# A change to a kernel

A Trainium2 kernel in raw Bass. Each change is traced through the code before it is run; then its result is given, and at the end why.

## The inputs

The reference program's inputs, by name, type and shape:

~~~text
x: float32 [16, 112, 112, 96]
L0_conv_qkv_w: float32 [96, 288]
L0_conv_qkv_b: float32 [288]
L0_conv_proj_w: float32 [96, 96]
L0_conv_proj_b: float32 [96]
L0_conv_rel_bias: float32 [169, 3]
L0_conv_ln1_g: float32 [96]
L0_conv_ln1_b: float32 [96]
L0_conv_ln2_g: float32 [96]
L0_conv_ln2_b: float32 [96]
L0_conv_fc1_w: float32 [96, 384]
L0_conv_fc1_b: float32 [384]
L0_conv_fc2_w: float32 [384, 96]
L0_conv_fc2_b: float32 [96]
L1_conv_dw_kernel: float32 [3, 3, 1, 96]
L1_conv_dw_bias: float32 [96]
L1_conv_pw_kernel: float32 [1, 1, 96, 96]
L1_conv_pw_bias: float32 [96]
L1_conv_gamma: float32 [96]
L1_conv_beta: float32 [96]
L1_conv_moving_mean: float32 [96]
L1_conv_moving_var: float32 [96]
~~~

## The kernel

This version passes the check below. Parts that the changes do not touch are left out, as marked.

~~~python
from contextlib import ExitStack
import numpy as np
import concourse.bass as bass
from concourse import mybir
ALU = mybir.AluOpType
ACT = mybir.ActivationFunctionType
F32 = mybir.dt.float32
AX_X = mybir.AxisListType.X
WS, SHIFT = 7, 3
NT = WS * WS
HW, C, HEADS = 112, 96, 3
HD = C // HEADS
NWIN = HW // WS
TOK = WS * HW
PT_ = WS * NWIN
HALF = TOK // 2
HID = 4 * C
MC = HID // 128
PAIRS = NWIN // 2
GROUPS = [(0, 3), (3, 3), (6, 2)]
HEAD_ORDER = ((0, 1, 2), (2, 0, 1))
HALVES = ((0, 4), (4, 3))
SCALE = float(HD) ** -0.5
LN_EPS, BN_EPS = 1e-4, 1e-3
MASKED = -100.0
MAP_W = HW + 2
AREA = 10
AREAS = 5
TOP_ROWS, LOW_ROWS = 5, 2
LOOP_FIRST = 6
KEYS = 4 * 16
UNROLL = 4
def swin_conv_kernel(nc, x, qkv_w, qkv_b, proj_w, proj_b, rel_bias_rt, ln1_g, ln1_b, ln2_g, ln2_b,
                     fc1_w, fc1_b, fc2_w, fc2_b, dw_kernel, dw_bias, pw_kernel, pw_bias, gamma, beta,
                     moving_mean, moving_var, eye, rolled_eye, mask, head_blocks, out):
    B = x.shape[0]
    NS = B * NWIN
    LOOPS = (NS - 3 - LOOP_FIRST) // UNROLL
    x_chunks = x.rearrange("b h (c j) f -> (b h c) (j f)", j=WS)
    out_rows = out.rearrange("b h w f -> (b h) w f")
    def nth(strip, tiles, tile):
        if isinstance(strip, int) and strip > NS - 1:
            return tiles * NS
        return tiles * strip + tile + 1
    def wait(eng, sem, count):
        if isinstance(count, int) and count <= 0:
            return
        eng.wait_ge(sem, count)
    def has(strip):
        return not isinstance(strip, int) or 0 <= strip < NS
    def start(value, most):
        if isinstance(value, int):
            return value
        return nc.s_assert_within(value, 0, most,
                                  skip_runtime_bounds_check_because="it follows from the strip's number")
    def steps(eng, step, first=-2):
        for t in range(first, LOOP_FIRST):
            step(t, t % UNROLL)
        with eng.Fori(0, LOOPS) as it:
            for u in range(UNROLL):
                step(it * UNROLL + (LOOP_FIRST + u), (LOOP_FIRST + u) % UNROLL)
        for t in range(LOOP_FIRST + UNROLL * LOOPS, NS + 4):
            step(t, t % UNROLL)
    def is_zero(value, period):
        return 1 - (value + period - 1) // period
    def area_of_strip(s):
        k = s % NWIN
        own = k % 2 + (k + 1) // NWIN + is_zero(s % (2 * NWIN), 2 * NWIN) * 3 \
            + is_zero((s + NWIN) % (2 * NWIN), 2 * NWIN) * 4
        return own * AREA
    def area_below_strip(s):
        k = (s + 1) % NWIN
        below = k % 2 + (k + 1) // NWIN + is_zero((s + 1) % (2 * NWIN), 2 * NWIN) * 4 \
            + is_zero((s + 1 + NWIN) % (2 * NWIN), 2 * NWIN) * 3
        return below * AREA
    with ExitStack() as ctx:
        def sb(name, *shape):
            return ctx.enter_context(nc.sbuf_tensor(name, list(shape), F32))
        def sem(name):
            return ctx.enter_context(nc.semaphore(name))
# ... lines 81 to 88 left out
        wpw = sb("wpw", C + 1, C)
# ... lines 90 to 94 left out
        x_in = sb("x_in", PT_, 4, WS, C)
        xn = sb("xn", PT_, WS, C)
        x1 = sb("x1", PT_, WS, C)
        x1n = sb("x1n", PT_, WS, C)
# ... lines 99 to 103 left out
        prob = sb("prob", 128, PAIRS * HEADS, 64)
        vbd = sb("vbd", 128, 2, NWIN * C + HD)
        probT = sb("probT", 128, 4, 3, 128)
        attnT = sb("attnT", C + 1, NT, NWIN)
        x1T = sb("x1T", C, TOK)
        hT = sb("hT", 128, MC, TOK)
        acc = sb("acc", C + 1, WS, HW)
        ymap = sb("ymap", C, AREAS * AREA, MAP_W)
        smax = sb("smax", 128, PAIRS * HEADS)
        ssum = sb("ssum", 128, PAIRS * HEADS)
        srec = sb("srec", 128, PAIRS * HEADS)
        ln = [{name: sb(f"{name}{i}", PT_, *shape) for name, shape in
               (("stats", (WS, 6)), ("sum", (WS,)), ("diff", (WS,)), ("dev", (WS,)), ("between", (WS,)),
                ("within", (WS,)), ("minus_mean", (WS,)), ("var_eps", (WS,)), ("rstd", (WS,)),
                ("offset", (WS,)))} for i in (1, 2)]
        bank = [ctx.enter_context(nc.psum_tensor(f"bank{i}", [128, 512], F32)) for i in range(8)]
# ... lines 120 to 125 left out
        xt_psum, q_psum, k_psum, v_psum = sem("xt_psum"), sem("q_psum"), sem("k_psum"), sem("v_psum")
        s_psum, pt_psum, o_psum, proj_psum = sem("s_psum"), sem("pt_psum"), sem("o_psum"), sem("proj_psum")
        x1t_psum, h_psum, y_psum, yt_psum = sem("x1t_psum"), sem("h_psum"), sem("y_psum"), sem("yt_psum")
        pw_psum = sem("pw_psum")
        xt_ready, q_ready, k_copied, exp_done = sem("xt_ready"), sem("q_ready"), sem("k_copied"), sem("exp_done")
        pt_ready, o_ready, x1t_ready = sem("pt_ready"), sem("o_ready"), sem("x1t_ready")
        h_ready, ymap_ready, out_ready = sem("h_ready"), sem("ymap_ready"), sem("out_ready")
        xn_ready, x1n_ready = sem("xn_ready"), sem("x1n_ready")
        s_biased, max_ready, sum_done, rec_ready = sem("s_biased"), sem("max_ready"), sem("sum_done"), sem("rec_ready")
        v_ready, y_ready, x1_ready = sem("v_ready"), sem("y_ready"), sem("x1_ready")
        stats_done = [sem("stats1_done"), sem("stats2_done")]
        parts_done = [sem("parts1_done"), sem("parts2_done")]
        halves_done = [sem("halves1_done"), sem("halves2_done")]
        ln_ready = [sem("ln1_ready"), sem("ln2_ready")]
        top_done, low_done = sem("top_done"), sem("low_done")
        shifted, p_ready = sem("shifted"), sem("p_ready")
        rstd_done = [sem("rstd1_done"), sem("rstd2_done")]
        scale_ready = [sem("scale1_ready"), sem("scale2_ready")]
        bias0 = hT[:, 0, 0:HEADS * NT]
        maskt = hT[:, 1, 0:4 * NT].rearrange("p (a b m) -> p a b m", a=2, b=2)
        pw_raw = hT[0:C, 2, 0:C]
        qkv_raw = hT[0:C, 2, C:4 * C]
        proj_row = hT[0:1, 2, 4 * C:5 * C]
        w1_raw = x1T[:, 0:HID]
        rows = x1[0:1].rearrange("p j f -> p (j f)")
# ... lines 151 to 156 left out
        def _(sp):
# ... lines 158 to 167 left out
            for dst, src in const:
                sp.dma_start(dst, src).then_inc(const_loaded, 16)
            for dst, src in ((proj_b_row, proj_b), (pw_b_row, pw_bias), (gamma_row, gamma), (beta_row, beta),
                             (mean_row, moving_mean), (var_row, moving_var)):
                sp.dma_start(dst, src.rearrange("(u f) -> u f", u=1)).then_inc(rows_loaded, 16)
            def load(t, phase):
                s = t + 3
                if not has(s):
                    return
                slot = (phase + 3) % UNROLL
                wait(sp, x1_ready, nth(t - 1, 2, 1))
                image, k = s // NWIN, s % NWIN
                first = (image * HW + k * WS + SHIFT) * NWIN
# ... lines 181 to 185 left out
            def spread_keys(t):
                if not has(t + 1):
                    return
                wait(sp, s_psum, nth(t, 3, 2))
                wait(sp, k_copied, nth(t + 1, 2, 1))
                for h, part in ((0, 1), (1, 2), (2, 0), (2, 3)):
                    hp = slice(h * HD, (h + 1) * HD)
                    sp.dma_start(kbd[hp, part, :], kT[hp, :]).then_inc(k_ready, 16)
            def store(t, phase):
                i = t - 4
                if not has(i):
                    return
                slot = phase % 2
                wait(sp, out_ready, nth(i, 2, 1))
                image, k = i // NWIN, (i + 1) % NWIN
                top = image * HW + k * WS + 2
                low = image * HW + (k + 1) % NWIN * WS
                for row, at, n in ((top, 0, TOP_ROWS), (low, TOP_ROWS, LOW_ROWS)):
                    sp.dma_start(out_rows[bass.ds(start(row, B * HW - n), n)].rearrange("r w f -> w r f"),
                                 o_tile[:, slot, at:at + n]).then_inc(out_stored[slot], 16)
            def step(t, phase):
                load(t, phase)
                spread_keys(t)
                store(t, phase)
# ... lines 210 to 229 left out
        def _(pe):
# ... lines 231 to 244 left out
            def scores(t):
                if not has(t):
                    return
                wait(pe, q_ready, nth(t, 2, 1))
                wait(pe, k_ready, KEYS * nth(t, 1, 0))
                for g, (first, n) in enumerate(GROUPS):
                    if g == 0:
                        wait(pe, xt_ready, nth(t + 1, 2, 1))
                    elif g == 1:
                        wait(pe, y_ready, nth(t - 2, 2, 1))
                    else:
                        wait(pe, ymap_ready, nth(t - 2, 2, 1))
                    for p in range(n):
                        for side in range(2):
                            w = 2 * (first + p) + side
                            mm = pe.matmul(bank[g][64 * side:64 * side + 64, p * HEADS * NT:(p + 1) * HEADS * NT],
                                           qT[:, w * NT:w * NT + 64],
                                           kbd[:, 1 - (first + p) % 2:4 - (first + p) % 2, w * NT:(w + 1) * NT],
                                           start=True, stop=True)
                    mm.then_inc(s_psum, 1)
            def queries_keys(t):
                if not has(t + 1):
                    return
                wait(pe, xt_ready, nth(t + 1, 2, 1))
                for u in range(2):
                    if u == 0:
                        wait(pe, pt_ready, nth(t - 1, 4, 1))
                    else:
                        wait(pe, ymap_ready, nth(t - 2, 2, 0))
                    pe.matmul(bank[3 + u][0:C, 0:HALF], wqkv[:, 0:C], xT[:, 8 * u:8 * u + 8, 0, 0:NT],
                              start=True, stop=True).then_inc(q_psum, 1)
                for u in range(2):
                    if u == 0:
                        wait(pe, x1_ready, nth(t - 1, 2, 0))
                    else:
                        wait(pe, o_ready, nth(t - 1, 2, 1))
                    pe.matmul(bank[5 + u][0:C, 0:HALF], wqkv[:, C:2 * C], xT[:, 8 * u:8 * u + 8, 0, 0:NT],
                              start=True, stop=True).then_inc(k_psum, 1)
            def values(t):
                if not has(t + 1):
                    return
                for i in range(4):
                    if i < 2:
                        wait(pe, s_biased, nth(t, 3, i + 1))
                    else:
                        wait(pe, q_ready, nth(t + 1, 2, i - 2))
                    for j in range(4):
                        w = 4 * i + j
                        mm = pe.matmul(bank[1 + i][:, j * C:(j + 1) * C], xT[:, w], wqkv[:, 2 * C:3 * C],
                                       start=True, stop=True)
                    mm.then_inc(v_psum, 1)
            def turn_x1(t):
                if not has(t - 1):
                    return
                wait(pe, x1n_ready, nth(t - 1, 1, 0))
                for i, (js, b) in enumerate(((range(0, 4), 7), (range(4, 7), 0))):
                    if i == 0:
                        wait(pe, x1_ready, nth(t - 1, 2, 1))
                        wait(pe, out_ready, nth(t - 4, 2, 0))
                    else:
                        wait(pe, s_biased, nth(t, 3, 0))
                        wait(pe, out_ready, nth(t - 4, 2, 1))
                    for a, j in enumerate(js):
                        mm = pe.transpose(bank[b][0:C, a * PT_:(a + 1) * PT_], x1n[:, j, :], ident[0:PT_, 0:PT_])
                    mm.then_inc(x1t_psum, 1)
            def mlp(t):
                if not has(t - 1):
                    return
                for i in range(2 * MC):
                    half, m = i // MC, i % MC
                    first, n = ((0, 4), (4, 3))[half]
                    if m == 0:
                        wait(pe, x1t_ready, nth(t - 1, 2, half))
                    if i < 2:
                        wait(pe, k_copied, nth(t + 1, 2, i))
                    elif i == 2:
                        wait(pe, x1t_ready, nth(t - 1, 2, 0))
                    else:
                        wait(pe, h_ready, nth(t - 1, 6, i - 3))
                    pe.matmul(bank[5 + i % 3][:, 0:n * PT_], w1[:, m * 128:(m + 1) * 128],
                              x1T[:, first * PT_:(first + n) * PT_], start=True, stop=True).then_inc(h_psum, 1)
                for half, (first, n) in enumerate(((0, 4), (4, 3))):
                    wait(pe, h_ready, nth(t - 1, 6, 3 * half + 2))
                    if half == 0:
                        wait(pe, x1t_ready, nth(t - 1, 2, 1))
                    else:
                        wait(pe, v_ready, nth(t + 1, 4, 0))
                    for a in range(n):
                        j = first + a
                        for m in range(MC):
                            mm = pe.matmul(bank[half][0:PT_, a * C:(a + 1) * C], hT[:, m, j * PT_:(j + 1) * PT_],
                                           w2[:, m, :], start=(m == 0), stop=(m == MC - 1))
                    mm.then_inc(y_psum, 1)
            def turn_probs(t, d):
                wait(pe, p_ready, nth(t, 3, (2 * d + 1) // 3))
                if d < 3:
                    wait(pe, v_ready, nth(t + 1, 4, d + 1))
                else:
                    wait(pe, pt_ready, nth(t, 4, 0))
                b = bank[(2, 3, 4, 2)[d]]
                for i, slot in enumerate((0, 4, 2)):
                    mm = pe.transpose(b[:, i * 128:(i + 1) * 128], prob[:, 6 * d + slot:6 * d + slot + 2, :], ident[:])
                mm.then_inc(pt_psum, 1)
            def weigh_values(t, phase, d):
                if d == 0:
                    wait(pe, v_ready, nth(t, 4, 3))
                    wait(pe, h_ready, nth(t - 1, 6, 3))
                if d == 2:
# ... lines 353 to 363 left out
                if d % 2:
                    mm.then_inc(o_psum, 1)
            def attend(t, phase):
                if not has(t):
                    return
                turn_probs(t, 0)
                turn_probs(t, 1)
                turn_probs(t, 2)
                weigh_values(t, phase, 0)
                turn_probs(t, 3)
                for d in range(1, 4):
                    weigh_values(t, phase, d)
            def turn_x(t):
                if not has(t + 2):
                    return
                wait(pe, xn_ready, nth(t + 2, 1, 0))
                for i, (js, perm, b) in enumerate(((range(3, 7), ident[0:PT_, 0:PT_], 7),
                                                   (range(0, 3), roll[:], 0))):
                    if i == 0:
                        wait(pe, h_ready, nth(t - 1, 6, 5))
                    else:
                        wait(pe, y_ready, nth(t - 1, 2, 0))
                    for a, j in enumerate(js):
                        mm = pe.transpose(bank[b][0:C, a * PT_:(a + 1) * PT_], xn[:, j, :], perm)
                    mm.then_inc(xt_psum, 1)
            def pointwise(t):
                if not has(t - 4):
                    return
                wait(pe, top_done, nth(t - 4, 9, 8))
                wait(pe, low_done, nth(t - 4, 9, 8))
                for i, ((first, n), b) in enumerate(zip(HALVES, (7, 0))):
                    if i == 0:
                        wait(pe, x1_ready, nth(t - 1, 2, 1))
                    else:
                        wait(pe, s_biased, nth(t, 3, 0))
                    wait(pe, out_ready, nth(t - 5, 2, i))
                    for a in range(n):
                        mm = pe.matmul(bank[b][0:HW, a * C:(a + 1) * C], acc[:, first + a, :], wpw[:],
                                       start=True, stop=True)
                    mm.then_inc(pw_psum, 1)
            def turn_y(t):
                if not has(t - 1):
                    return
                for i, (first, n, b) in enumerate(((0, 4, 4), (4, 3, 2))):
                    wait(pe, y_ready, nth(t - 1, 2, i))
                    wait(pe, pt_ready, nth(t, 4, i + 2))
                    for a in range(n):
                        mm = pe.transpose(bank[b][0:C, a * PT_:(a + 1) * PT_], x1[:, first + a, :],
                                          ident[0:PT_, 0:PT_])
                    mm.then_inc(yt_psum, 1)
            def project(t):
                if not has(t):
                    return
                wait(pe, o_ready, nth(t, 2, 1))
                for i, (first, n, b) in enumerate(((0, 4, 5), (4, 3, 7))):
                    if i == 1:
                        wait(pe, xt_ready, nth(t + 2, 2, 0))
                    for a in range(n):
                        j = first + a
                        col = j - SHIFT if j >= SHIFT else j - SHIFT + WS
                        mm = pe.matmul(bank[b][0:PT_, a * C:(a + 1) * C],
                                       attnT[:, col * WS:(col + 1) * WS, :], wproj[:],
                                       start=True, stop=True)
                    mm.then_inc(proj_psum, 1)
            def step(t, phase):
                scores(t)
                queries_keys(t)
                pointwise(t)
                values(t)
                turn_x1(t)
                mlp(t)
                attend(t, phase)
                turn_x(t)
                turn_y(t)
                project(t)
            steps(pe, step)
        @block.scalar
        def _(act):
            act.wait_ge(dve_set, 14)
            act.wait_ge(pool_cleared, 2)
            def exps(t, g):
                if not has(t):
                    return
                first, n = GROUPS[g]
                wait(act, shifted, nth(t, 3, g))
                p = prob[:, HEADS * first:HEADS * (first + n), 0:NT]
                act.activation(p, p, ACT.Exp).then_inc(exp_done, 1)
            def queries_keys(t):
                if not has(t + 1):
                    return
                wait(act, s_psum, nth(t, 3, 2))
                for u in range(2):
                    wait(act, q_psum, nth(t + 1, 2, u))
                    act.activation(qT[:, u * HALF:(u + 1) * HALF], bank[3 + u][0:C, 0:HALF], ACT.Identity,
                                   bias=bqkv[:, 0:1], scale=SCALE).then_inc(q_ready, 1)
                wait(act, k_ready, KEYS * nth(t, 1, 0))
                for u in range(2):
                    wait(act, k_psum, nth(t + 1, 2, u))
                    act.activation(kT[:, u * HALF:(u + 1) * HALF], bank[5 + u][0:C, 0:HALF], ACT.Identity,
                                   bias=bqkv[:, 1:2]).then_inc(k_copied, 1)
            def outputs(t, phase):
                if not has(t - 4):
                    return
                slot = phase % 2
                wait(act, out_stored[slot], 32 * ((t - 4) // 2))
                for i, ((first, n), b) in enumerate(zip(HALVES, (7, 0))):
                    wait(act, pw_psum, nth(t - 4, 2, i))
                    act.copy(o_tile[:, slot, first:first + n],
                             bank[b][0:HW, 0:n * C].rearrange("p (r f) -> p r f", r=n)).then_inc(out_ready, 1)
            def normalise(which, s, dst, src, ready):
                b = ln[which]
                wait(act, scale_ready[which], nth(s, 1, 0))
                for j in range(WS):
                    last = act.activation(dst[:, j], src[:, j], ACT.Identity, bias=b["offset"][:, j:j + 1],
                                          scale=b["rstd"][:, j:j + 1])
                last.then_inc(ready, 1)
            def x1_turned(t):
                if not has(t - 1):
                    return
                wait(act, h_psum, nth(t - 2, 6, 5))
                for i, (first, n, b) in enumerate(((0, 4, 7), (4, 3, 0))):
                    wait(act, x1t_psum, nth(t - 1, 2, i))
                    act.copy(x1T[:, first * PT_:(first + n) * PT_], bank[b][0:C, 0:n * PT_]).then_inc(x1t_ready, 1)
            def gelus(t):
                if not has(t - 1):
                    return
                wait(act, y_psum, nth(t - 2, 2, 1))
                for i in range(2 * MC):
                    half, m = i // MC, i % MC
                    first, n = ((0, 4), (4, 3))[half]
                    wait(act, h_psum, nth(t - 1, 6, i))
                    act.activation(hT[:, m, first * PT_:(first + n) * PT_], bank[5 + i % 3][:, 0:n * PT_],
                                   ACT.Gelu_apprx_tanh, bias=bfc1[:, m:m + 1]).then_inc(h_ready, 1)
            def probs_turned(t):
                if not has(t):
                    return
                wait(act, o_psum, nth(t - 1, 2, 1))
                for d in range(4):
                    wait(act, pt_psum, nth(t, 4, d))
                    act.copy(probT[:, d].rearrange("p i n -> p (i n)"), bank[(2, 3, 4, 2)[d]][:, 0:384])\
                        .then_inc(pt_ready, 1)
            def attention_out(t):
# ... lines 506 to 509 left out
                for u in range(2):
# ... lines 511 to 516 left out
                    if u == 1:
                        last = act.copy(dst[:, 0, far:], src[:, 7, far:])
                    last.then_inc(o_ready, 1)
            def x_turned(t):
                if not has(t + 2):
                    return
                wait(act, v_psum, nth(t + 1, 4, 3))
                for i, (first, n, b) in enumerate(((0, 4, 7), (4, 3, 0))):
                    wait(act, xt_psum, nth(t + 2, 2, i))
                    src = bank[b][0:C, 0:n * PT_].rearrange("p (n w) -> p n w", w=NWIN)
                    src = src.unsqueeze(1).broadcast_to([C, 2, n * WS, NWIN])
                    dst = xT[:].rearrange("p w d n -> p d n w")[:, :, first * WS:(first + n) * WS, :]
                    act.copy(dst, src).then_inc(xt_ready, 1)
            def into_map(t, phase):
                if not has(t - 1):
# ... lines 532 to 541 left out
                for i, ((first, n), b) in enumerate(zip(HALVES, (4, 2))):
                    wait(act, yt_psum, nth(s, 2, i))
                    src = bank[b][0:C, 0:n * PT_].rearrange("p (j r c) -> p j r c", j=n, r=WS)
                    for r0, nr, row in parts:
                        dst = ymap[:, bass.ds(start(row, AREAS * AREA - nr), nr), 1:1 + HW].rearrange("p r (c j) -> p j r c", j=WS)
                        last = act.activation(dst[:, first:first + n], src[:, :, r0:r0 + nr, :], ACT.Relu,
                                              bias=cols[:, 4:5])
                    last.then_inc(ymap_ready, 1)
            def step(t, phase):
                queries_keys(t)
                outputs(t, phase)
                if has(t - 1):
                    wait(act, x1t_psum, nth(t - 2, 2, 1))
                    normalise(1, t - 1, x1n, x1, x1n_ready)
                exps(t, 0)
                exps(t, 1)
                x1_turned(t)
                exps(t, 2)
                gelus(t)
                if has(t + 2):
                    wait(act, xt_psum, nth(t + 1, 2, 1))
                    normalise(0, t + 2, xn, x_in[:, (phase + 2) % UNROLL], xn_ready)
                probs_turned(t)
                attention_out(t)
                x_turned(t)
                into_map(t, phase)
            steps(act, step)
        @block.vector
        def _(dve):
# ... lines 571 to 575 left out
            dve.wait_ge(pe_set, 1)
            dve.tensor_tensor(bfc1[:], bank[1][:, 0:MC], bfc1[:], ALU.add).then_inc(dve_set, 1)
            dve.tensor_tensor(bqkv[:], bank[0][0:C, 0:3], bqkv[:], ALU.add).then_inc(dve_set, 1)
            dve.wait_ge(dve_set, 3)
            dve.tensor_scalar(bqkv[:, 0:1], bqkv[:, 0:1], SCALE, None, ALU.mult).then_inc(dve_set, 1)
            dve.tensor_scalar(wqkv[:], qkv_raw, cols[:, 0:1], None, ALU.mult).then_inc(dve_set, 1)
            dve.wait_ge(pe_set, 2)
            dve.tensor_tensor(proj_row, bank[3][0:1, 0:C], proj_b_row, ALU.add).then_inc(dve_set, 1)
            dve.tensor_scalar(w1[:], w1_raw, cols[:, 2:3], None, ALU.mult).then_inc(dve_set, 1)
            dve.tensor_scalar(var_eps, var_row, BN_EPS, None, ALU.add).then_inc(dve_set, 1)
            dve.wait_ge(pool_set, 1)
            dve.tensor_tensor(inv_row, std_row, gamma_row, ALU.mult).then_inc(dve_set, 1)
            dve.tensor_tensor(row_a, bank[2][0:1, 0:C], pw_b_row, ALU.add).then_inc(dve_set, 1)
            dve.wait_ge(dve_set, 10)
            dve.tensor_tensor(row_b, row_a, mean_row, ALU.subtract).then_inc(dve_set, 1)
            dve.wait_ge(dve_set, 11)
            dve.tensor_tensor(row_a, row_b, inv_row, ALU.mult).then_inc(row_step := sem("row_step"), 1)
            dve.wait_ge(row_step, 1)
            dve.tensor_tensor(pw_row, row_a, beta_row, ALU.add).then_inc(dve_set, 1)
            dve.wait_ge(pe_set, 3)
            dve.tensor_tensor(wpw[0:C], bank[4][0:C, 0:C], pw_raw, ALU.mult).then_inc(dve_set, 1)
            dve.wait_ge(bias_doubled, 16)
            for last_strip in range(2):
                for p in range(PAIRS):
                    m = maskt[:, last_strip, p // (PAIRS - 1)]
                    for i, h in enumerate(HEAD_ORDER[p % 2]):
                        last = dve.tensor_tensor(table[:, last_strip, HEADS * p + i], bias0[:, h * NT:(h + 1) * NT],
                                                 m, ALU.add)
            last.then_inc(dve_set, 1)
            dve.wait_ge(dve_set, 14)
            dve.wait_ge(pool_cleared, 2)
            dve.wait_ge(row_moved, 32)
            def add_bias(t, phase, g):
                if not has(t):
                    return
                first, n = GROUPS[g]
                if g == 0:
                    wait(dve, pt_psum, nth(t - 1, 4, 3))
                wait(dve, s_psum, nth(t, 3, g))
                which = (t % NWIN + 1) // NWIN if phase == UNROLL - 1 else 0
                bias = (table[:, which] if isinstance(which, int) else table[:, bass.ds(start(which, 1), 1)].squeeze(1))
                dst = prob[:, HEADS * first:HEADS * (first + n), 0:NT]
                dve.tensor_tensor(dst,
                                  bank[g][:, 0:n * HEADS * NT].rearrange("p (a m) -> p a m", m=NT),
                                  bias[:, HEADS * first:HEADS * (first + n)],
                                  ALU.add).then_inc(s_biased, 1)
            def find_max(t, g):
                if not has(t):
                    return
                first, n = GROUPS[g]
                at = slice(HEADS * first, HEADS * (first + n))
                wait(dve, s_biased, nth(t, 3, g))
                dve.tensor_reduce(smax[:, at], prob[:, at, 0:NT], AX_X, ALU.max).then_inc(max_ready, 1)
            def add_up(t, g):
                if not has(t):
                    return
                first, n = GROUPS[g]
                at = slice(HEADS * first, HEADS * (first + n))
                wait(dve, exp_done, nth(t, 3, g))
                p = prob[:, HEADS * first:HEADS * (first + n), 0:NT]
                dve.tensor_reduce(ssum[:, at], p, AX_X, ALU.add).then_inc(sum_done, 1)
                wait(dve, sum_done, nth(t, 3, g))
                dve.reciprocal(srec[:, at], ssum[:, at]).then_inc(rec_ready, 1)
            def tap(t, i):
                c = t - 3
                if not has(c):
                    return
                dy, dx = i // 3 - 1, i % 3
                top = area_below_strip(c) + 1 + dy
                low = top + TOP_ROWS + ((c + 1) % NWIN + 1) // NWIN
                if i == 0:
                    wait(dve, ymap_ready, nth(c + 1, 2, 1))
                    wait(dve, pw_psum, nth(t - 4, 2, 1))
                for row, at, n, done in ((top, 0, TOP_ROWS, top_done), (low, TOP_ROWS, LOW_ROWS, low_done)):
                    src = ymap[:, bass.ds(start(row, AREAS * AREA - n), n), dx:dx + HW]
                    dst = acc[0:C, at:at + n, :]
                    if i == 0:
                        dve.tensor_scalar(dst, src, taps[:, 0:1], None, ALU.mult).then_inc(done, 1)
                    else:
                        wait(dve, done, nth(c, 9, i - 1))
                        dve.scalar_tensor_tensor(out=dst, in0=src, scalar=taps[:, i:i + 1], in1=dst,
                                                 op0=ALU.mult, op1=ALU.add).then_inc(done, 1)
            def values(t, phase, i):
                if not has(t + 1):
                    return
                wait(dve, o_psum, nth(t - 1, 2, 1))
                wait(dve, v_psum, nth(t + 1, 4, i))
                dst = vbd[:, (phase + 1) % 2, 4 * i * C:4 * (i + 1) * C].rearrange("p (w f) -> p w f", w=4)
                dve.tensor_tensor(dst, bank[1 + i][:, 0:4 * C].rearrange("p (w f) -> p w f", w=4), heads[:],
                                  ALU.mult).then_inc(v_ready, 1)
            def norm_stats(which, s, src, eps):
                b = ln[which]
                for j in range(WS):
                    last = dve.bn_stats(b["stats"][:, j], src[:, j])
                last.then_inc(stats_done[which], 1)
                st = b["stats"]
                wait(dve, stats_done[which], nth(s, 1, 0))
                dve.tensor_tensor(b["sum"][:], st[:, :, 1], st[:, :, 4], ALU.add)
                dve.tensor_tensor(b["diff"][:], st[:, :, 1], st[:, :, 4], ALU.subtract)
                dve.tensor_tensor(b["dev"][:], st[:, :, 2], st[:, :, 5], ALU.add).then_inc(parts_done[which], 1)
                wait(dve, parts_done[which], nth(s, 1, 0))
                dve.tensor_scalar(b["minus_mean"][:], b["sum"][:], -0.5, None, ALU.mult)
                dve.scalar_tensor_tensor(out=b["between"][:], in0=b["diff"][:], scalar=0.25, in1=b["diff"][:],
                                         op0=ALU.mult, op1=ALU.mult)
                dve.tensor_scalar(b["within"][:], b["dev"][:], 1.0 / C, eps, ALU.mult, ALU.add)\
                    .then_inc(halves_done[which], 1)
                wait(dve, halves_done[which], nth(s, 1, 0))
                dve.tensor_tensor(b["var_eps"][:], b["between"][:], b["within"][:], ALU.add)\
                    .then_inc(ln_ready[which], 1)
            def norm_x(t, phase):
                if not has(t + 2):
                    return
                slot = (phase + 2) % UNROLL
                wait(dve, xn_ready, nth(t + 1, 1, 0))
                wait(dve, x_loaded[slot], 32 * ((t + 2) // UNROLL + 1))
                norm_stats(0, t + 2, x_in[:, slot], LN_EPS)
            def add_x1(t):
                if not has(t - 1):
                    return
                wait(dve, x1n_ready, nth(t - 1, 1, 0))
                wait(dve, x1_ready, nth(t - 1, 2, 1))
                for i, (first, n) in enumerate(((0, 4), (4, 3))):
                    wait(dve, y_psum, nth(t - 1, 2, i))
                    js = slice(first, first + n)
                    dve.tensor_tensor(x1[:, js], bank[i][0:PT_, 0:n * C].rearrange("p (j f) -> p j f", j=n),
                                      x1[:, js], ALU.add).then_inc(y_ready, 1)
            def add_x(t, phase):
                if not has(t):
                    return
                wait(dve, yt_psum, nth(t - 1, 2, 1))
                for i, (first, n, b) in enumerate(((0, 4, 5), (4, 3, 7))):
                    wait(dve, proj_psum, nth(t, 2, i))
                    js = slice(first, first + n)
                    dve.tensor_tensor(x1[:, js], bank[b][0:PT_, 0:n * C].rearrange("p (j f) -> p j f", j=n),
                                      x_in[:, phase, js], ALU.add).then_inc(x1_ready, 1)
                wait(dve, x1_ready, nth(t, 2, 1))
                norm_stats(1, t, x1, LN_EPS)
            def step(t, phase):
                for g in range(3):
                    add_bias(t, phase, g)
                for g in range(3):
                    find_max(t, g)
                tap(t, 0)
                tap(t, 1)
                values(t, phase, 0)
                values(t, phase, 1)
                add_up(t, 0)
                add_up(t, 1)
                values(t, phase, 2)
                values(t, phase, 3)
                add_up(t, 2)
                norm_x(t, phase)
                tap(t, 2)
                tap(t, 3)
                add_x1(t)
                for i in range(4, 9):
                    tap(t, i)
                add_x(t, phase)
            steps(dve, step)
        @block.gpsimd
        def _(pool):
            pool.memset(bias0, 0.0).then_inc(pool_cleared, 1)
            pool.memset(mh_row, -0.5)
            pool.memset(minus_half[:], -0.5)
# ... lines 740 to 743 left out
            pool.memset(qT[:, TOK:], 0.0)
            pool.memset(ymap[:], 0.0).then_inc(pool_cleared, 1)
            pool.wait_ge(pool_cleared, 2)
            pool.wait_ge(dve_set, 8)
            pool.tensor_tensor(std_row, var_eps, mh_row, ALU.pow).then_inc(pool_set, 1)
            def shift(t, g):
                if not has(t):
                    return
                first, n = GROUPS[g]
                wait(pool, max_ready, nth(t, 3, g))
                p = prob[:, HEADS * first:HEADS * (first + n), 0:NT]
                m = smax[:, HEADS * first:HEADS * (first + n)].unsqueeze(2).broadcast_to([128, HEADS * n, NT])
                pool.tensor_tensor(p, p, m, ALU.subtract).then_inc(shifted, 1)
            def divide(t, g):
                if not has(t):
                    return
                first, n = GROUPS[g]
                wait(pool, rec_ready, nth(t, 3, g))
                p = prob[:, HEADS * first:HEADS * (first + n), 0:NT]
                r = srec[:, HEADS * first:HEADS * (first + n)].unsqueeze(2).broadcast_to([128, HEADS * n, NT])
                pool.tensor_tensor(p, p, r, ALU.mult).then_inc(p_ready, 1)
            def root(which, s):
                b = ln[which]
                wait(pool, ln_ready[which], nth(s, 1, 0))
                pool.tensor_tensor(b["rstd"][:], b["var_eps"][:], minus_half[0:PT_], ALU.pow)\
                    .then_inc(rstd_done[which], 1)
                wait(pool, rstd_done[which], nth(s, 1, 0))
                pool.tensor_tensor(b["offset"][:], b["minus_mean"][:], b["rstd"][:], ALU.mult)\
                    .then_inc(scale_ready[which], 1)
            def step(t, phase):
                if has(t - 1):
                    root(1, t - 1)
                shift(t, 0)
                shift(t, 1)
                shift(t, 2)
                for g in range(3):
                    divide(t, g)
                if has(t + 2):
                    root(0, t + 2)
            steps(pool, step)
_F = "float32"
_BLOCK = "L0_conv_"
_CONV = "L1_conv_"
_INS = ([_BLOCK + n for n in ("qkv_w", "qkv_b", "proj_w", "proj_b", "rel_bias", "ln1_g", "ln1_b", "ln2_g", "ln2_b",
                              "fc1_w", "fc1_b", "fc2_w", "fc2_b")]
# ... lines 789 to 813 left out
def kernel(**inputs):
# ... lines 815 to 818 left out
    def give(name, a):
        a = np.ascontiguousarray(a)
        arrays[name] = a
        args.append(nc.dram_tensor(name, a.shape, mybir.dt.from_np(a.dtype), kind="ExternalInput").ap())
# ... lines 823 to 838 left out
    args.append(nc.dram_tensor("out_0", shape, F32, kind="ExternalOutput").ap())
# ... lines 840 to 843 left out
~~~

## The check

Each version is built for the chip and then run in the instruction-level simulator with its race detector on. The run must end, and the outputs must be finite and agree with the reference within bounds. A version can fail by a data race, a semaphore race, a deadlock, NaN or inf, wrong values, a read of memory that it has not written, or a refusal by the build. The simulator fills memory that was never written with NaN and refuses most reads of bytes that still belong to an earlier tile.

## Change 1, to the kernel above

~~~diff
--- before.py
+++ after.py
@@ -27,6 +27,7 @@
 AREA = 10
 AREAS = 5
 TOP_ROWS, LOW_ROWS = 5, 2
+ACT_NORM = 4
 LOOP_FIRST = 6
 KEYS = 4 * 16
 UNROLL = 4
@@ -107,7 +108,7 @@
         attnT = sb("attnT", C + 1, NT, NWIN)
         x1T = sb("x1T", C, TOK)
         hT = sb("hT", 128, MC, TOK)
-        acc = sb("acc", C + 1, WS, HW)
+        acc = sb("acc", C + 1, 2, WS, HW)
         ymap = sb("ymap", C, AREAS * AREA, MAP_W)
         smax = sb("smax", 128, PAIRS * HEADS)
         ssum = sb("ssum", 128, PAIRS * HEADS)
@@ -141,6 +142,7 @@
         shifted, p_ready = sem("shifted"), sem("p_ready")
         rstd_done = [sem("rstd1_done"), sem("rstd2_done")]
         scale_ready = [sem("scale1_ready"), sem("scale2_ready")]
+        xn_rest, x1n_rest = sem("xn_rest"), sem("x1n_rest")
         bias0 = hT[:, 0, 0:HEADS * NT]
         maskt = hT[:, 1, 0:4 * NT].rearrange("p (a b m) -> p a b m", a=2, b=2)
         pw_raw = hT[0:C, 2, 0:C]
@@ -280,10 +282,10 @@
                         wait(pe, o_ready, nth(t - 1, 2, 1))
                     pe.matmul(bank[5 + u][0:C, 0:HALF], wqkv[:, C:2 * C], xT[:, 8 * u:8 * u + 8, 0, 0:NT],
                               start=True, stop=True).then_inc(k_psum, 1)
-            def values(t):
+            def values(t, tiles):
                 if not has(t + 1):
                     return
-                for i in range(4):
+                for i in tiles:
                     if i < 2:
                         wait(pe, s_biased, nth(t, 3, i + 1))
                     else:
@@ -297,21 +299,20 @@
                 if not has(t - 1):
                     return
                 wait(pe, x1n_ready, nth(t - 1, 1, 0))
+                wait(pe, x1n_rest, nth(t - 1, 1, 0))
                 for i, (js, b) in enumerate(((range(0, 4), 7), (range(4, 7), 0))):
                     if i == 0:
                         wait(pe, x1_ready, nth(t - 1, 2, 1))
-                        wait(pe, out_ready, nth(t - 4, 2, 0))
                     else:
                         wait(pe, s_biased, nth(t, 3, 0))
-                        wait(pe, out_ready, nth(t - 4, 2, 1))
                     for a, j in enumerate(js):
                         mm = pe.transpose(bank[b][0:C, a * PT_:(a + 1) * PT_], x1n[:, j, :], ident[0:PT_, 0:PT_])
                     mm.then_inc(x1t_psum, 1)
-            def mlp(t):
+            def hidden(t, half):
                 if not has(t - 1):
                     return
-                for i in range(2 * MC):
-                    half, m = i // MC, i % MC
+                for i in range(MC * half, MC * (half + 1)):
+                    m = i % MC
                     first, n = ((0, 4), (4, 3))[half]
                     if m == 0:
                         wait(pe, x1t_ready, nth(t - 1, 2, half))
@@ -323,8 +324,12 @@
                         wait(pe, h_ready, nth(t - 1, 6, i - 3))
                     pe.matmul(bank[5 + i % 3][:, 0:n * PT_], w1[:, m * 128:(m + 1) * 128],
                               x1T[:, first * PT_:(first + n) * PT_], start=True, stop=True).then_inc(h_psum, 1)
+            def second_layer(t):
+                if not has(t - 1):
+                    return
                 for half, (first, n) in enumerate(((0, 4), (4, 3))):
                     wait(pe, h_ready, nth(t - 1, 6, 3 * half + 2))
+                    wait(pe, out_ready, nth(t - 4, 2, half))
                     if half == 0:
                         wait(pe, x1t_ready, nth(t - 1, 2, 1))
                     else:
@@ -377,6 +382,7 @@
                 if not has(t + 2):
                     return
                 wait(pe, xn_ready, nth(t + 2, 1, 0))
+                wait(pe, xn_rest, nth(t + 2, 1, 0))
                 for i, (js, perm, b) in enumerate(((range(3, 7), ident[0:PT_, 0:PT_], 7),
                                                    (range(0, 3), roll[:], 0))):
                     if i == 0:
@@ -386,19 +392,19 @@
                     for a, j in enumerate(js):
                         mm = pe.transpose(bank[b][0:C, a * PT_:(a + 1) * PT_], xn[:, j, :], perm)
                     mm.then_inc(xt_psum, 1)
-            def pointwise(t):
+            def pointwise(t, phase):
                 if not has(t - 4):
                     return
                 wait(pe, top_done, nth(t - 4, 9, 8))
                 wait(pe, low_done, nth(t - 4, 9, 8))
-                for i, ((first, n), b) in enumerate(zip(HALVES, (7, 0))):
+                for i, ((first, n), b) in enumerate(zip(HALVES, (0, 1))):
                     if i == 0:
-                        wait(pe, x1_ready, nth(t - 1, 2, 1))
-                    else:
-                        wait(pe, s_biased, nth(t, 3, 0))
+                        wait(pe, x1t_ready, nth(t - 1, 2, 1))
+                    else:
+                        wait(pe, v_ready, nth(t + 1, 4, 0))
                     wait(pe, out_ready, nth(t - 5, 2, i))
                     for a in range(n):
-                        mm = pe.matmul(bank[b][0:HW, a * C:(a + 1) * C], acc[:, first + a, :], wpw[:],
+                        mm = pe.matmul(bank[b][0:HW, a * C:(a + 1) * C], acc[:, phase % 2, first + a, :], wpw[:],
                                        start=True, stop=True)
                     mm.then_inc(pw_psum, 1)
             def turn_y(t):
@@ -428,10 +434,14 @@
             def step(t, phase):
                 scores(t)
                 queries_keys(t)
-                pointwise(t)
-                values(t)
+                values(t, (0,))
                 turn_x1(t)
-                mlp(t)
+                values(t, (1, 2))
+                hidden(t, 0)
+                values(t, (3,))
+                pointwise(t, phase)
+                hidden(t, 1)
+                second_layer(t)
                 attend(t, phase)
                 turn_x(t)
                 turn_y(t)
@@ -448,7 +458,7 @@
                 wait(act, shifted, nth(t, 3, g))
                 p = prob[:, HEADS * first:HEADS * (first + n), 0:NT]
                 act.activation(p, p, ACT.Exp).then_inc(exp_done, 1)
-            def queries_keys(t):
+            def queries(t):
                 if not has(t + 1):
                     return
                 wait(act, s_psum, nth(t, 3, 2))
@@ -456,6 +466,9 @@
                     wait(act, q_psum, nth(t + 1, 2, u))
                     act.activation(qT[:, u * HALF:(u + 1) * HALF], bank[3 + u][0:C, 0:HALF], ACT.Identity,
                                    bias=bqkv[:, 0:1], scale=SCALE).then_inc(q_ready, 1)
+            def keys(t):
+                if not has(t + 1):
+                    return
                 wait(act, k_ready, KEYS * nth(t, 1, 0))
                 for u in range(2):
                     wait(act, k_psum, nth(t + 1, 2, u))
@@ -466,14 +479,14 @@
                     return
                 slot = phase % 2
                 wait(act, out_stored[slot], 32 * ((t - 4) // 2))
-                for i, ((first, n), b) in enumerate(zip(HALVES, (7, 0))):
+                for i, ((first, n), b) in enumerate(zip(HALVES, (0, 1))):
                     wait(act, pw_psum, nth(t - 4, 2, i))
                     act.copy(o_tile[:, slot, first:first + n],
                              bank[b][0:HW, 0:n * C].rearrange("p (r f) -> p r f", r=n)).then_inc(out_ready, 1)
             def normalise(which, s, dst, src, ready):
                 b = ln[which]
                 wait(act, scale_ready[which], nth(s, 1, 0))
-                for j in range(WS):
+                for j in range(ACT_NORM):
                     last = act.activation(dst[:, j], src[:, j], ACT.Identity, bias=b["offset"][:, j:j + 1],
                                           scale=b["rstd"][:, j:j + 1])
                 last.then_inc(ready, 1)
@@ -484,12 +497,12 @@
                 for i, (first, n, b) in enumerate(((0, 4, 7), (4, 3, 0))):
                     wait(act, x1t_psum, nth(t - 1, 2, i))
                     act.copy(x1T[:, first * PT_:(first + n) * PT_], bank[b][0:C, 0:n * PT_]).then_inc(x1t_ready, 1)
-            def gelus(t):
+            def gelus(t, half):
                 if not has(t - 1):
                     return
                 wait(act, y_psum, nth(t - 2, 2, 1))
-                for i in range(2 * MC):
-                    half, m = i // MC, i % MC
+                for i in range(MC * half, MC * (half + 1)):
+                    m = i % MC
                     first, n = ((0, 4), (4, 3))[half]
                     wait(act, h_psum, nth(t - 1, 6, i))
                     act.activation(hT[:, m, first * PT_:(first + n) * PT_], bank[5 + i % 3][:, 0:n * PT_],
@@ -548,16 +561,17 @@
                                               bias=cols[:, 4:5])
                     last.then_inc(ymap_ready, 1)
             def step(t, phase):
-                queries_keys(t)
-                outputs(t, phase)
+                queries(t)
                 if has(t - 1):
                     wait(act, x1t_psum, nth(t - 2, 2, 1))
                     normalise(1, t - 1, x1n, x1, x1n_ready)
-                exps(t, 0)
-                exps(t, 1)
+                keys(t)
                 x1_turned(t)
-                exps(t, 2)
-                gelus(t)
+                for g in range(3):
+                    exps(t, g)
+                gelus(t, 0)
+                outputs(t, phase)
+                gelus(t, 1)
                 if has(t + 2):
                     wait(act, xt_psum, nth(t + 1, 2, 1))
                     normalise(0, t + 2, xn, x_in[:, (phase + 2) % UNROLL], xn_ready)
@@ -636,7 +650,7 @@
                 dve.tensor_reduce(ssum[:, at], p, AX_X, ALU.add).then_inc(sum_done, 1)
                 wait(dve, sum_done, nth(t, 3, g))
                 dve.reciprocal(srec[:, at], ssum[:, at]).then_inc(rec_ready, 1)
-            def tap(t, i):
+            def tap(t, phase, i):
                 c = t - 3
                 if not has(c):
                     return
@@ -645,10 +659,10 @@
                 low = top + TOP_ROWS + ((c + 1) % NWIN + 1) // NWIN
                 if i == 0:
                     wait(dve, ymap_ready, nth(c + 1, 2, 1))
-                    wait(dve, pw_psum, nth(t - 4, 2, 1))
+                    wait(dve, pw_psum, nth(t - 5, 2, 1))
                 for row, at, n, done in ((top, 0, TOP_ROWS, top_done), (low, TOP_ROWS, LOW_ROWS, low_done)):
                     src = ymap[:, bass.ds(start(row, AREAS * AREA - n), n), dx:dx + HW]
-                    dst = acc[0:C, at:at + n, :]
+                    dst = acc[0:C, (phase + 1) % 2, at:at + n, :]
                     if i == 0:
                         dve.tensor_scalar(dst, src, taps[:, 0:1], None, ALU.mult).then_inc(done, 1)
                     else:
@@ -687,12 +701,14 @@
                     return
                 slot = (phase + 2) % UNROLL
                 wait(dve, xn_ready, nth(t + 1, 1, 0))
+                wait(dve, xn_rest, nth(t + 1, 1, 0))
                 wait(dve, x_loaded[slot], 32 * ((t + 2) // UNROLL + 1))
                 norm_stats(0, t + 2, x_in[:, slot], LN_EPS)
             def add_x1(t):
                 if not has(t - 1):
                     return
                 wait(dve, x1n_ready, nth(t - 1, 1, 0))
+                wait(dve, x1n_rest, nth(t - 1, 1, 0))
                 wait(dve, x1_ready, nth(t - 1, 2, 1))
                 for i, (first, n) in enumerate(((0, 4), (4, 3))):
                     wait(dve, y_psum, nth(t - 1, 2, i))
@@ -715,21 +731,20 @@
                     add_bias(t, phase, g)
                 for g in range(3):
                     find_max(t, g)
-                tap(t, 0)
-                tap(t, 1)
+                tap(t, phase, 0)
                 values(t, phase, 0)
+                tap(t, phase, 1)
                 values(t, phase, 1)
-                add_up(t, 0)
-                add_up(t, 1)
+                tap(t, phase, 2)
                 values(t, phase, 2)
+                for g in range(3):
+                    add_up(t, g)
+                norm_x(t, phase)
                 values(t, phase, 3)
-                add_up(t, 2)
-                norm_x(t, phase)
-                tap(t, 2)
-                tap(t, 3)
+                tap(t, phase, 3)
                 add_x1(t)
                 for i in range(4, 9):
-                    tap(t, i)
+                    tap(t, phase, i)
                 add_x(t, phase)
             steps(dve, step)
         @block.gpsimd
@@ -762,7 +777,7 @@
                 p = prob[:, HEADS * first:HEADS * (first + n), 0:NT]
                 r = srec[:, HEADS * first:HEADS * (first + n)].unsqueeze(2).broadcast_to([128, HEADS * n, NT])
                 pool.tensor_tensor(p, p, r, ALU.mult).then_inc(p_ready, 1)
-            def root(which, s):
+            def root(which, s, dst, src, done):
                 b = ln[which]
                 wait(pool, ln_ready[which], nth(s, 1, 0))
                 pool.tensor_tensor(b["rstd"][:], b["var_eps"][:], minus_half[0:PT_], ALU.pow)\
@@ -770,16 +785,22 @@
                 wait(pool, rstd_done[which], nth(s, 1, 0))
                 pool.tensor_tensor(b["offset"][:], b["minus_mean"][:], b["rstd"][:], ALU.mult)\
                     .then_inc(scale_ready[which], 1)
+                for j in range(ACT_NORM, WS):
+                    last = pool.tensor_scalar(dst[:, j], src[:, j], b["minus_mean"][:, j:j + 1],
+                                              b["rstd"][:, j:j + 1], ALU.add, ALU.mult)
+                last.then_inc(done, 1)
             def step(t, phase):
                 if has(t - 1):
-                    root(1, t - 1)
+                    wait(pool, x1t_psum, nth(t - 2, 2, 1))
+                    root(1, t - 1, x1n, x1, x1n_rest)
                 shift(t, 0)
                 shift(t, 1)
                 shift(t, 2)
                 for g in range(3):
                     divide(t, g)
                 if has(t + 2):
-                    root(0, t + 2)
+                    wait(pool, xt_psum, nth(t + 1, 2, 1))
+                    root(0, t + 2, xn, x_in[:, (phase + 2) % UNROLL], xn_rest)
             steps(pool, step)
 _F = "float32"
 _BLOCK = "L0_conv_"
~~~

### Trace

1. The diff, in order.
- `ACT_NORM = 4`: new split point for seven normalised columns.
- `acc` becomes [97, 2, 7, 112]; 3136 bytes more per partition.
- Semaphores `xn_rest`, `x1n_rest` added.
- PE `values(t, tiles)`: same banks 1 to 4, issued in pieces.
- PE `turn_x1`: gains `x1n_rest`, loses both `out_ready(t - 4)` waits; banks 7, 0.
- PE `mlp` split into `hidden(t, half)` (banks 5 to 7) and `second_layer` (banks 0, 1), which gains `out_ready(t - 4, half)`.
- PE `turn_x` gains `xn_rest`.
- PE `pointwise`: banks (7, 0) become (0, 1), with new waits and acc slot `phase % 2`.
- PE order: scores, queries_keys, values 0, turn_x1, values 1 and 2, hidden 0, values 3, pointwise, hidden 1, second_layer, attend and the rest.
- ACT: `queries`/`keys` split, outputs read banks 0, 1 between the gelu halves, normalise does four columns, exps follow x1_turned.
- DVE: acc slot `(phase + 1) % 2`, wait `pw_psum(t - 5)`, `*_rest` waits, reordered step.
- Pool: `root` also writes columns 4 to 6 of xn or x1n.

2. Acc slots. Step t=6 taps strip 3 into slot (2+1)%2 = 1. Step 7 has phase 3, pointwise strip 3, slot 1: they agree. Step 8 taps strip 5 into slot (0+1)%2 = 1 and waits `pw_psum` for nth(3,2,1) = 8, strip 3's second pointwise increment. The reuse is ordered. Pointwise waits for strip 3's `top_done` and `low_done` at 36 each. Row C of acc is set in an unprinted constant line; nothing printed shows its index, so it is not judged.

3. Pool arithmetic. `tensor_scalar(dst, src, minus_mean, rstd, add, mult)` gives (x - mean)·rstd, the same value as ACT's rstd·x + offset with offset = minus_mean·rstd. All operands are SBUF, within the rule that GpSimd cannot touch PSUM. Are rstd and minus_mean ready? `rstd_done` is waited for before the offset, and `ln_ready` follows `halves_done`, which follows minus_mean. Columns 0..3 and 4..6 cover all seven.

4. Overwrites around Pool's part. x1n(t-1) is written after `x1t_psum` nth(t-2,2,1), so its previous readers have finished; xn(t+2) waits for `xt_psum` of t+1. DVE changes x1 after `x1n_rest(t-1)`, and norm_x changes the statistics after `xn_rest(t+1)`. The x_in slot is reloaded after `x1_ready` of that strip, which stands behind turn_x's `xn_rest` wait and the projection. Closed by those waits.

5. Can the new orders deadlock? At t=10 PE turn_x1 needs x1n(9), which ACT now issues before keys; Pool's root precedes shift. PE values 0 needs only `s_biased` 32. Hidden 0 needs `k_copied(11)` and `x1t_ready(9,0)`, available without any exp. DVE's values 2 needs v_psum tile 2, issued right after turn_x1. Pointwise needs v_ready(11,0), which DVE gives before add_up. ACT gelus 0 needs exps, whose chain is DVE find_max and Pool shift. ACT outputs come after gelus 0, and PE pointwise stands after hidden 0. Hidden 1 needs `h_ready` tiles 0..2, already given by gelus 0. No cycle.

6. Bank 0 in a middle trip, t=10. Scores g=0 is read by add_bias; turn_x1 half 1 waits for `s_biased` 31; pointwise half 0 waits for `x1t_ready(9,1)`; second_layer waits for `out_ready(6,0)`; turn_x waits for `y_ready(9,0)`. Bank 7 no longer has an output reader, so the removed `out_ready` waits leave turn_x1 covered by `x1_ready(9,1)`. Each use follows the previous evacuation.

7. Bank 1 in the same trip. Scores g=1, then values 0 after `s_biased` nth(10,3,1) = 32, then DVE reads it and posts `v_ready(11,0)`, then pointwise half 1, then second_layer half 1 after `out_ready(6,1)`. This is a closed chain, but its first link to add_bias goes through PE `values(t)`.

8. What holds that link when values is skipped? At t = NS-1, `has(t + 1)` is false, so `values` returns for all tile groups. `scores(NS-1)` still writes bank 1, and `add_bias(t, phase, 1)` reads `bank[1]`. Pointwise still runs, since `has(t - 4)` holds: NS is B·16, so for B=1 this is t=15, strip 11. Its half 1 writes `bank[1][0:HW, ...]` after `wait(pe, v_ready, nth(t + 1, 4, 0))`. With strip 16 > 15, nth returns 4·16 = 64; DVE's values of step 14 already reached 64. That wait says nothing about step 15's bias add.

9. Does another PE wait before pointwise cover it? At t=15:
- scores: q_ready 32, k_ready, xt_ready, y_ready and ymap_ready of strip 13; all precede the write's reader.
- turn_x1: `x1n_ready(14)`, `x1n_rest(14)` and `x1_ready(14,1)` come from before Pool's shift or from DVE step 14; `s_biased` nth(15,3,0) = 46 covers add_bias g=0 only, whereas g=1 posts 47.
- hidden 0: `k_copied` 32 (capped), `x1t_ready(14,0)`. No `h_ready` wait occurs for i = 0..2.
- pointwise: `top_done`/`low_done` 108 for strip 11, from DVE step 14; `x1t_ready(14,1)`; `out_ready(10, i)`, from ACT step 14.

10. Could `x1t_ready(14,1)` carry the order through ACT? In the new ACT step, x1_turned precedes all `exps`, so no `shifted` wait, hence no `max_ready` or `s_biased` 47, stands before that increment. The other ACT waits there (`x1t_psum(13,1)`, `scale_ready`, `h_psum(13,5)`, `x1t_psum(14,i)`) are also independent of add_bias g=1. Formerly bank 1's next writer in this step was the second layer, behind `h_ready(14,5)`, hence behind exps. Pointwise used banks 7 and 0 then.

11. So PE's pointwise half-1 write and DVE's add_bias g=1 read touch bank 1, partitions 0..111, in step NS-1 with no wait between them. The Trainium skill's PSUM page says a TensorE write against a VectorE read of the same bank and quadrant is a collision and calls for semaphore guarding by bank. In time, the read would usually finish first, since add_bias g=1 follows g=0 on DVE and PE has transposes and hidden matmuls to run; the order is nevertheless absent.

12. The later tail. At t=NS the scores are gone; bank 1's last reader was add_x1(NS-1), which precedes add_x and so x1n(NS-1), awaited by turn_x1. At t=NS+1 pointwise strip NS-3 waits for tap 8 from DVE step NS, after add_x1 in that strict FIFO. At NS+2 and NS+3, `out_ready(t - 5, i)` guards reuse. Bank 0 at t=15 is held by `s_biased` 46 and `x1t_ready`. These add no fault.

13. Weighing: the operands, arithmetic, slot parity and progress hold. One unguarded pair stands out, at step NS-1 in bank 1, present for every batch because the capped `v_ready` count cannot stand for the skipped values tile. A detector that follows semaphore order should report it before outputs are compared; one that sees only overlap in time might let it pass. The forecast is a data race.

Verdict before the run: it fails with a data race (chance of passing: 14 in 100).

### Result

The version failed with a data race.

~~~text
PsumBankConflict: PSUM bank conflict (core 0): PE WRITE(bank4) and the earlier DVE READ(bank4) both use PSUM bank 4, partitions 0-31, and nothing orders them: the earlier instruction is DVE instruction #96 and engine PE is only synchronized with DVE instructions through #95.
Prior Instruction I-5989 : DVE TensorTensor wait:S[v_psum]>=4 out=[dt.float32@vbd_set+1152:[[3136, 128], [1, 384]]] in=[dt.float32@bank4_set:[[512, 128], [1, 384]], dt.float32@heads_set:[[384, 128], [1, 384]]] op=AluOpType.mult  update:S[v_ready]++1
Current Instruction I-713 :  PE Matmult out=[dt.float32@bank4_set:[[512, 96], [1, 392]]] in=[dt.float32@xT_set+1024:[[2048, 96], [128, 8], [1, 49]], dt.float32@wqkv_set:[[288, 96], [1, 96]]] start_tensor_calc=True stop_tensor_calc=True tile_size=(128, 128) tile_position=(0, 0)  update:S[q_psum]++1
~~~

## Trying a fix

The message sets the PE write of `bank4` (`q_psum`, second half of `queries_keys`) against DVE #96, tile 3 of `values`, waiting `v_psum>=4`, so step -1. At t=0 the write's only `u == 1` wait, `ymap_ready` nth(-2, 2, 0) = -3, is skipped. Before, `values` 3 preceded `norm_x(-1)`, hence `xn_ready(1)`, `turn_x` and the `xt_ready` PE awaits; the change put `values(t, phase, 3)` after `norm_x`. Later steps have `turn_probs` d=2. A repair must supply `v_ready` of strip t, tile 3, before that write; the wait keeps the new DVE order. Steps 8 to 11 found the same slip in `bank[1]`: at NS-1 the capped `v_ready` misses `add_bias` g=1, so `pointwise` must await `s_biased`.

~~~diff
--- before.py
+++ after.py
@@ -274,4 +274,5 @@
                     else:
                         wait(pe, ymap_ready, nth(t - 2, 2, 0))
+                        wait(pe, v_ready, nth(t, 4, 3))
                     pe.matmul(bank[3 + u][0:C, 0:HALF], wqkv[:, 0:C], xT[:, 8 * u:8 * u + 8, 0, 0:NT],
                               start=True, stop=True).then_inc(q_psum, 1)
@@ -403,4 +404,5 @@
                     else:
                         wait(pe, v_ready, nth(t + 1, 4, 0))
+                    wait(pe, s_biased, nth(t, 3, i))
                     wait(pe, out_ready, nth(t - 5, 2, i))
                     for a in range(n):
~~~

At t=0 PE now waits for `v_ready` 4, posted by the bank 4 read itself; at t=-1 the count is 0 and is skipped. DVE's tile 3 needs only PE work of the step before, so no cycle arises. `s_biased` nth(t, 3, i) follows scores already issued, and past the last strip it is capped at 3·NS. The remaining risk is an order in left-out lines, such as `into_map`, that the reordering also lost. Chance of passing: 83 in 100.

The patched version passed the check.

The run confirms the `v_ready` and `s_biased` waits together, not singly or on a chip. The patch cures the fault and keeps the change's reordering. For i=0, `s_biased` is redundant: `turn_x1` already gives it, or the count is capped. "needs only PE work" is false: DVE's tile 3 also stands behind `norm_x`, which waits for `x_loaded`. "`pointwise` must await `s_biased`" is too strong: `max_ready` also follows that read. "A repair must supply `v_ready`" is too strong as well: tile 3 put back before `norm_x` would restore the old order, at the cost of part of the reordering.

## Why change 1 failed

The deciding rule is in the message and in the Trainium skill's PSUM page: two engines on one bank and quadrant need semaphore order. A skipped wait supplies none, and a count already reached orders only what its counted increments follow. Before the change, at t=0, DVE's queue order alone placed the read ahead of `norm_x`, on which the `xt_ready` that PE awaited depends. That page makes an overlap a collision whose reads mostly return wrong data, so a chip is exposed too; whether the two would overlap in time was not run.

The trace in hindsight. The forecast had the right class by a different pair: the trace built it on bank 1 at step NS-1 (steps 8 to 11), while the message names bank 4. Step 13 is false: "One unguarded pair stands out"; at least two did. Step 1 names "reordered step" for DVE, but no later step tests `norm_x` moving ahead of tile 3, or the first trips of `queries_keys`. The counts in steps 8 and 9 recompute: 64, 46, 47, 108. The hole they show stands in the printed code, and the patched version closes it with `wait(pe, s_biased, nth(t, 3, i))`, 47 at t=15 for i=1. No result shows that pair by itself.

To carry over. When an engine's order is changed, list which earlier reads another engine had covered only through a later instruction's semaphore, and test the next writer of each PSUM bank or other reused buffer at the first and last trips too, where `has` skips blocks and `nth` gives counts that are skipped or capped.
